# A change to a kernel

A Trainium2 kernel in raw Bass. Each change is traced through the code before it is run; then its result is given, and at the end why.

## The inputs

From the reference program:

~~~python
kernel_name = 'mk_gnn_preln_d4_gnn_r8_d1b5dc'
~~~

The reference program's inputs, by name, type and shape:

~~~text
x: float32 [384, 1024]
src: int32 [6144]
dst: int32 [6144]
edge_type_5: int32 [6144]
edge_type_8: int32 [6144]
edge_weight: float32 [6144]
L0_gnn_edge_type_weights: float32 [4]
L0_gnn_wq: float32 [1024, 1024]
L0_gnn_bq: float32 [1024]
L0_gnn_wk: float32 [1024, 1024]
L0_gnn_bk: float32 [1024]
L0_gnn_wv: float32 [1024, 1024]
L0_gnn_bv: float32 [1024]
L0_gnn_wiq: float32 [1024, 1024]
L0_gnn_biq: float32 [1024]
L0_gnn_wik: float32 [1024, 1024]
L0_gnn_bik: float32 [1024]
L0_gnn_wiv: float32 [1024, 1024]
L0_gnn_biv: float32 [1024]
L0_gnn_wo: float32 [1024, 1024]
L0_gnn_bo: float32 [1024]
L1_gnn_weight: float32 [8, 1024, 1024]
L1_gnn_root: float32 [1024, 1024]
L1_gnn_bias: float32 [1024]
L1_gnn_w_gate: float32 [2048, 1024]
L1_gnn_b_gate: float32 [1024]
L2_gnn_W_self0: float32 [1024, 1024]
L2_gnn_W_neigh0: float32 [1024, 1024]
L2_gnn_b0: float32 [1024]
L2_gnn_W_self1: float32 [1024, 1024]
L2_gnn_W_neigh1: float32 [1024, 1024]
L2_gnn_b1: float32 [1024]
L3_gnn_bias: float32 [1024]
~~~

## The kernel

This version passes the check below. Parts that the changes do not touch are left out, as marked.

~~~python
from contextlib import ExitStack
import concourse.bass as bass
from concourse import mybir
ALU = mybir.AluOpType
ACT = mybir.ActivationFunctionType
AX = mybir.AxisListType
F32 = mybir.dt.float32
F32R = mybir.dt.float32r
I32 = mybir.dt.int32
P = 128
RING = 4
EPS = 1e-5
MASKED = -1e30
def need(eng, sem, value):
    if not (isinstance(value, int) and value <= 0):
        eng.wait_ge(sem, value)
# ... lines 17 to 23 left out
def build(nc, x, src, dst, et5, et8, ew, etw, wq, bq, wk, bk, wv, bv, wiq, biq, wik, bik, wiv, biv,
          wo, bo, rel_w, root, bias1, w_gate, b_gate, w_self0, w_neigh0, b0, w_self1, w_neigh1, b1,
          bias3, out):
    N, D = x.shape
    E = src.shape[0]
    R = rel_w.shape[0]
    H = 16
    DH = D // H
    NT = N // P
    KT = D // P
    EC = E // P
    HALF = D // 2
# ... lines 36 to 42 left out
    with ctx:
        def sb(name, shape, dt, scope=ctx):
            return scope.enter_context(nc.sbuf_tensor(name, shape, dt))
        def sem(name):
            return ctx.enter_context(nc.semaphore(name))
        xres = sb("xres", [P, NT, D], F32)
        ident = sb("ident", [P, P], F32)
        ones_r = sb("ones_r", [P, P], F32R)
        total_r = sb("total_r", [P, NT, N], F32R)
        mask = sb("mask", [P, NT, N], F32)
        with ExitStack() as scope:
            sc_more = sb("sc_more", [P, 2, NT, N], F32, scope)
        rel_r = sb("rel_r", [P, 2, NT, N], F32R)
# ... lines 56 to 74 left out
        mv = sb("mv", [P, NT, 2], F32)
        std = sb("std", [P, NT, 1], F32)
        rstd = sb("rstd", [P, NT, 1], F32)
        shift = sb("shift", [P, NT, 1], F32)
# ... lines 79 to 85 left out
        whi_row = [w[:, :, :].rearrange("p k n -> p (k n)") for w in whi]
        wlo_row = [w[:, :, :].rearrange("p k n -> p (k n)") for w in wlo]
# ... lines 88 to 90 left out
            h0 = sb("h0", [P, NT, D], F32, scope)
# ... lines 92 to 113 left out
        with ExitStack() as scope:
            h = sb("h", [P, NT, D], F32, scope)
            h_row = [sb(f"h_row_{s}", [P, NT, D], F32R, scope) for s in ("hi", "lo")]
# ... lines 117 to 123 stand in the diff
        tanh_u = rows_b[:, :, :].rearrange("p r c -> p (r c)").rearrange("p (t d) -> p t d", t=NT)
        u_t = [a[:, :, :].rearrange("p t d -> p (t d)").rearrange("p (k n) -> p k n", k=KT)
# ... lines 126 to 132 left out
        ps = ctx.enter_context(nc.psum_tensor("ps", [P, 8, 512], F32))
        names = """x_in edges_in etw_in bcol_in brow_in out_stored
# ... lines 135 to 144 left out
            probs_turned pt_hi pt_lo pv_done spread_made spread_read pair_made pair_hi pair_lo last_lo
            y_evacuated y_turned y_added
# ... lines 147 to 153 stand in the diff
        mask_scattered = [sem(f"mask_scattered{q}") for q in range(GROUP)]
        counts_added = [sem(f"counts_added{q}") for q in range(GROUP)]
        weights_added = [sem(f"weights_added{q}") for q in range(GROUP)]
        rel_in = [sem(f"rel_in{i}") for i in range(2)]
# ... lines 158 to 160 left out
        T_ROOT = 7 * KT
        T_REL = T_ROOT + KT
        T_GX = T_REL + R * KT
        T_GU = T_GX + KT
        T_S0 = T_GU + KT
        T_N0 = T_S0 + KT
        T_S1 = T_N0 + KT
        T_N1 = T_S1 + KT
        T_END = T_N1 + KT
        W_CREDIT = RING
# ... lines 171 to 181 stand in the diff
            return (g * (KT // RING) + (j // RING + 1)) * 16 + (PIECES - 1) * 16 * (T_WO // RING)
# ... lines 183 to 187 left out
        def others(c):
            g = c // GROUP % (CHUNKS // GROUP)
            return slice(GROUP * P * g, GROUP * P * (g + 1)), slice(P * (GROUP - 1 - c % GROUP),
# ... lines 191 to 196 stand in the diff
        @block.sync
        def _(sp_):
            x_rows = x.rearrange("(t p) d -> p t d", p=P)
            for nt in range(NT):
                sp_.dma_start(xres[:, nt, :], x_rows[:, nt, :]).then_inc(x_part[nt], 16)
# ... lines 202 to 301 left out
            load(T_GX, lambda i: w_gate[bass.ds(i * P + D, P), :], KT // RING)
            load(T_GU, rows(w_gate), KT // RING)
            landed(sp_, weights_added, EC)
# ... lines 305 to 318 stand in the diff
            def turn_edges():
                pe.wait_ge(S["edge_rows"], 1)
                for f in range(4):
                    mm = pe.transpose(ps[:, 0, EC * f:EC * f + EC], e_row[:, f, :], ident[0:EC, 0:EC])
                mm.then_inc(S["edges_turned"], 1)
            def turn(y, source, f):
                need(pe, S["turn_lo"], y - 1)
# ... lines 326 to 331 stand in the diff
                if j >= 2:
                    pe.wait_ge(S["w_lo"], g * KT + (j - 1))
                for k in range(KT):
                    mm = pe.transpose(ps[:, 4 - 2 * (j % 2) + k // 4, P * (k % 4):P * (k % 4) + P],
                                      raw[j % RING][:, P * k:P * k + P], ident[:, :])
                mm.then_inc(S["weight_turned"], 1)
            def column_tile(g, j, a, ready=None):
                pe.wait_ge(S["w_lo"], g * KT + (j + 1))
                i = 0
                for k in range(KT):
                    if ready:
                        ready(k)
                    for stationary, moving in ((whi, 0), (whi, 1), (wlo, 0)):
                        mm = pe.matmul(ps[:, j % 2, 0:N], stationary[j % RING][:, k, :],
# ... lines 346 to 488 left out
            def row_tile(t, slot, stationary, k, nt, first=False, last=False):
                for a, weight in ((0, whi_row), (0, wlo_row), (1, whi_row)):
                    for f in range(2):
                        mm = pe.matmul(ps[:, 2 * nt + f, :], stationary[a][:, k, P * nt:P * nt + P],
                                       weight[slot][:, HALF * f:HALF * f + HALF],
                                       start=first and a == 0 and weight is whi_row,
                                       stop=last and a == 1, skip_group_check=True)
                return mm
            def row_block(t, slot, stationary, k, first=False, bank_free=None):
                pe.wait_ge(S["w_lo"], t + 1)
                for nt in range(NT):
                    if bank_free:
                        bank_free(nt)
                    mm = row_tile(t, slot, stationary, k, nt, first)
                mm.then_inc(S["w_used"], 1)
            def last_two_blocks(t, one, two, two_ready):
                pe.wait_ge(S["w_lo"], t + 2)
                row_tile(t, (KT - 2) % RING, *one, 0)
                row_tile(t, (KT - 2) % RING, *one, 1)
                two_ready()
                for nt in range(NT):
                    if nt == NT - 1:
                        mm = row_tile(t, (KT - 2) % RING, *one, nt)
# ... lines 512 to 522 stand in the diff
                if k:
                    pe.wait_ge(S["agg_read"], q * (KT + 1) + k)
                i = 0
                for s in range(NT):
                    for a in range(2):
                        mm = pe.matmul(ps[:, 7 - k % 2, 0:N], h_row[a][:, s, P * k:P * k + P],
                                       edges[:, s, :], start=i == 0, stop=i == 2 * NT - 1)
                        i += 1
                mm.then_inc(S["agg_ready"], 1)
            def aggregated(q, k):
                pe.wait_ge(S["mean_hi"], q * KT + (k + 1))
# ... lines 534 to 551 stand in the diff
                        sum_edges(q, edges, k + 1)
                    elif not last:
                        start_relation(q + 1, following, ready,
                                       lambda: pe.wait_ge(S["agg_read"], (q + 1) * (KT + 1)))
# ... lines 556 to 581 stand in the diff
                         counts_in(pair * 2 + 2, 0))
            relation(R - 2, T_REL + (R - 2) * KT, slots[0], False, slots[1], counts_in(R - 1, 1))
            relation(R - 1, T_REL + (R - 1) * KT, slots[1], True)
            pe.wait_ge(S["agg_read"], R * (KT + 1))
            for k in range(KT):
# ... lines 587 to 618 stand in the diff
                act.dma_start(e_in[:, f, :], field.rearrange("(c p) -> c p", p=P)).then_inc(S["edges_in"], 16)
# ... lines 620 to 622 left out
            def norm_std(n, nt):
                act.wait_ge(S["var_ready"], NT * n + nt + 1)
                act.activation(std[:, nt, :], mv[:, nt, 1:2], ACT.Sqrt, bias=epsc[:, 0:1]).then_inc(S["std_ready"], 1)
            def norm_relu(n, nt, target, parts):
                act.wait_ge(S["shift_ready"], NT * n + nt + 1)
                for part in parts:
                    act.activation(target[:, nt, part], xres[:, nt, part], ACT.Relu, bias=shift[:, nt, :],
                                   scale=rstd[:, nt, :]).then_inc(S["h_ready"], 1)
# ... lines 631 to 649 stand in the diff
                               xres[:, nt, :].rearrange("p (b f i) -> p b f i", f=KT, b=4)[:, :, k0:k1],
                               ACT.Relu, bias=shift[:, nt, :], scale=rstd[:, nt, :]).then_inc(S["h_ready"], 1)
# ... lines 652 to 656 left out
            HALVES = [slice(0, HALF), slice(HALF, D)]
# ... lines 658 to 673 left out
            def row_high_at(t):
                row_high(t, t % RING, use_of_slot(t // KT, t % KT))
# ... lines 676 to 785 left out
            def row_parts(n):
                for nt in range(NT):
                    act.wait_ge(S["h_ready"], H_ALL[n + 1])
                    if n == 1:
                        act.wait_ge(S["w_used"], T_S0 + W_CREDIT)
                    if n == 2:
                        act.wait_ge(S["agg_ready"], (KT + 1) * (R + 1))
# ... lines 793 to 806 stand in the diff
                    if isinstance(t0, int):
                        if t0 + k + 2 < T_END:
                            row_high_at(t0 + k + 2)
                    else:
                        row_high(t0 + (k + 2), (k + 2) % RING, use_of_slot(q + T_REL // KT, k + 2))
                    if k < KT - 1:
                        act.wait_ge(S["w_used"], t0 + (k + W_CREDIT))
                        mean_high(q, k + 1)
# ... lines 815 to 822 stand in the diff
            relation(R - 1, T_REL + (R - 1) * KT, True)
            for k in range(KT):
                row_high_at(T_GX + k + 2)
                turned_high(Y_U + k, u_t[0][:, k, :])
                if k == 0:
                    bias_row(b_gate, "u_ready", 2 * NT)
# ... lines 829 to 856 stand in the diff
            dve.sem_inc(S["w_used"], W_CREDIT)
# ... lines 858 to 862 left out
            def half_stats(nt, f):
                dve.bn_stats(stats[:, nt, f, :], xres[:, nt, HALF * f:HALF * f + HALF]).then_inc(S["half_stats_made"], 1)
            def var_of(n, nt):
                dve.wait_ge(S["half_stats_made"], 2 * NT * n + (NT + nt + 1 if n == 1 else 2 * nt + 2))
                dve.bn_aggr(mv[:, nt, :], stats[:, nt, :, :].rearrange("p a b -> p (a b)")).then_inc(S["var_ready"], 1)
            def norm_stats(n, nt):
                half_stats(nt, 0)
                half_stats(nt, 1)
                var_of(n, nt)
# ... lines 872 to 885 stand in the diff
            for nt in range(NT):
# ... lines 887 to 902 left out
            def meet(n):
# ... lines 904 to 908 left out
                cols, later = others(c)
# ... lines 910 to 914 left out
                    dve.sem_inc(S["rows_free"], 1)
# ... lines 916 to 921 stand in the diff
                dve.transpose(wt[j % 2], raw[j % RING][:, :]).then_inc(S["tile_turned"], 1)
            def tile_low(g, j):
                dve.wait_ge(S["w_hi"], g * KT + (j + 1))
                dve.tensor_tensor(wlo[j % RING][:, :, :].rearrange("p f (c o) -> p f c o", c=4), wt_tiles[j % 2],
                                  whi[j % RING][:, :, :].bitcast(F32).rearrange("p f (c o) -> p f c o", c=4),
                                  ALU.subtract).then_inc(S["w_lo"], 1)
# ... lines 928 to 965 left out
            def row_low(t, slot):
                dve.wait_ge(S["w_hi"], t + 1)
                dve.tensor_tensor(wlo_row[slot], raw[slot][:, :], whi_row[slot].bitcast(F32), ALU.subtract)\
                   .then_inc(S["w_lo"], 1)
# ... lines 970 to 1067 left out
            for j in range(KT):
# ... lines 1069 to 1074 left out
                if 4 < j:
                    dve.wait_ge(S["y_added"], KT // 2)
                    half_stats(j - 5, 0)
            add_y(KT - 1)
            dve.wait_ge(S["y_added"], KT)
# ... lines 1080 to 1098 stand in the diff
                c = r * CHUNKS + j
                if j == 0:
# ... lines 1101 to 1104 left out
                cols, _ = others(j)
# ... lines 1106 to 1111 left out
            def relation(q, t0, last, i=None):
                for k in range(KT):
                    if not isinstance(t0, int) or t0 + k + 2 < T_END:
                        row_low(t0 + (k + 2), (k + 2) % RING)
                    if k < KT - 1:
                        read_sums(q, k + 1)
                    if i is not None and k < CHUNKS:
                        sum_weights(q, i, k)
# ... lines 1120 to 1145 stand in the diff
                        dve.tensor_tensor(target[:, nt, half], ps[:, 2 * nt + f, :], brow[:, half], ALU.add)\
                           .then_inc(S[done], 1)
            dve.wait_ge(S["brow_in"], 16)
            add_bias(0, T_GX - 1, u, "u_ready")
# ... lines 1150 to 1206 stand in the diff
                dve.tensor_tensor(u[:, nt, 0:N], u[:, nt, 0:N], ps[:, nt, 0:N], ALU.add).then_inc(S["out_done"], 1)
        @block.gpsimd
        def _(pool):
            link = Chain(pool, S["pool_chain"])
            pool.memset(ident[:, :], 0.0).then_inc(S["ident_made"], 1)
# ... lines 1212 to 1284 left out
            def row_parts(n):
                for nt in range(NT):
                    pool.wait_ge(S["row_hi"], NT * n + nt + 1)
                    pool.tensor_tensor(h_row[1][:, nt, :], h[:, nt, :], h_row[0][:, nt, :].bitcast(F32), ALU.subtract)\
# ... lines 1289 to 1295 stand in the diff
                    pool.wait_ge(S["total_made"], r * NT + nt + 1)
                else:
                    pool.wait_ge(S["total_made"], NT)
                pool.wait_ge(rel_in[r % 2], 16 * (r // 2 + 1))
                pool.tensor_tensor(total_r[:, nt, :], total_r[:, nt, :].bitcast(F32),
                                   rel_r[:, r % 2, nt, :].bitcast(F32), ALU.add).then_inc(S["total_made"], 1)
            def add_weights(c):
# ... lines 1303 to 1306 left out
                    landed(pool, weights_added, c)
# ... lines 1308 to 1314 stand in the diff
            mean_low(0, 0)
            for r in range(R):
                for k in range(KT):
                    if r < R - 1 or k < KT - 1:
                        mean_low(r, k + 1)
                    if k < NT:
# ... lines 1321 to 1326 stand in the diff
            for nt in range(NT):
# ... lines 1328 to 1330 left out
                pool.tensor_tensor(xres[:, nt, :], xres[:, nt, :], h[:, nt, :], ALU.add).then_inc(S["gate_sum"], 1)
# ... lines 1332 to 1343 left out
                pool.tensor_tensor(u[:, nt, :], xres[:, nt, :], brow[:, :], ALU.add).then_inc(S["out_based"], 1)
# ... lines 1345 to 1366 left out
~~~

## The check

Each version is built for the chip and then run in the instruction-level simulator with its race detector on. The run must end, and the outputs must be finite and agree with the reference within bounds. A version can fail by a data race, a semaphore race, a deadlock, NaN or inf, wrong values, a read of memory that it has not written, or a refusal by the build. The simulator fills memory that was never written with NaN and refuses most reads of bytes that still belong to an earlier tile. The race detector takes semaphore waits and drains, with what follows from them, as order. Queue order serves between TensorE's matmuls and transposes, except in the row-tile case below; on another engine it does not order a compute instruction's write after an earlier compute instruction's read, whatever the distance. It also counts as data races, when nothing orders them, two engines on one PSUM bank and 32-partition quadrant, reads included; two matmuls from different row tiles of one tiling mode into one bank and quadrant; and two Pool instructions in which different Q7 cores both read or both write the same 16 partitions, the cores being counted from each operand's start partition. A wait on an engine's compute instruction covers its earlier compute instructions. Most reads of SBUF or PSUM bytes last written under another tensor's name are refused, padding included.

## Change 1, to the kernel above

~~~diff
--- before.py
+++ after.py
@@ -117,7 +117,7 @@
             h_t = [sb(f"h_t_{s}", [P, KT, N], F32R, scope) for s in ("hi", "lo")]
             mean_f = sb("mean_f", [P, 2, N], F32, scope)
             mean = [sb(f"mean_{s}", [P, 2, N], F32R, scope) for s in ("hi", "lo")]
-            cnt = sb("cnt", [P, N], F32, scope)
+            planes = sb("planes", [P, N], F32R, scope)
             inv = sb("inv", [P, N], F32, scope)
             u = sb("u", [P, NT, D], F32, scope)
             w3 = [sb(f"w3_{s}", [P, NT, N], F32R, scope) for s in ("hi", "lo")]
@@ -147,7 +147,7 @@
             row_hi row_lo agg_ready agg_read mean_hi mean_lo
             u_ready u_tanh gate_sum gate_product x_gated
             mid_ready x_based x_done w3_hi w3_lo out_based out_psum out_done
-            vec_chain pool_chain sum_ready inv_made held_vec held_pool""".split()
+            vec_chain pool_chain sum_ready half_ready planes_made inv_made held_vec held_pool""".split()
         S = {n: sem(n) for n in names}
         raw_in = [sem(f"raw_in{i}") for i in range(RING)]
         rows_in = [sem(f"rows_in{i}") for i in range(RING)]
@@ -171,11 +171,12 @@
         O_CREDIT = 2
         S_CREDIT = 2
         PAIR_AFTER = (17, 19, 21, 25, 27, 29)
-        Y_H1, Y_U, Y_H2, Y_MID, Y_H3 = (KT * n for n in range(5))
+        FIRST = KT // 2
+        TURNS = NT + KT - FIRST
+        Y_H1, Y_U, Y_H2, Y_MID, Y_H3 = 0, TURNS, TURNS + KT, 2 * TURNS + KT, 3 * TURNS + KT
         START = ((0, 0, KT), (1, 0, KT), (2, 0, KT // 2), (2, KT // 2, KT))
         def start_block(nt, k0, k1):
             return ps[:, 2 + 2 * nt + k0 // 4:2 + 2 * nt + k1 // 4, :].rearrange("p b (k n) -> p (b k) n", n=P)
-        H_FIRST = (3, 7, 13, 21, 25)
         H_ALL = (4, 10, 16, 22, 25)
         KEY, REL_KEY, KEY_T, TYPE = range(4)
         def use_of_slot(g, j):
@@ -191,6 +192,14 @@
                                                                     P * (2 * GROUP - 1 - c % GROUP))
         def score_bank(pair, nt):
             return 2 * (nt % 2) if pair else 4 - 2 * (nt % 2)
+        def place_of_mean(q, k):
+            return k % 3 if isinstance(q, int) and q >= R else k % 2
+        def sums_of(q, k):
+            i = place_of_mean(q, k)
+            return mean_f[:, i, :] if i < 2 else sc_more[:, 0, 0, :]
+        def mean_of(q, k, a):
+            i = place_of_mean(q, k)
+            return mean[a][:, i:i + 1, :] if i < 2 else rel_r[:, 0, 1 + a:2 + a, :]
         def hold(eng):
             eng.sem_inc(S["held_vec"] if eng is nc.vector else S["held_pool"], 1)
         block = ctx.enter_context(nc.Block())
@@ -305,14 +314,12 @@
             sp_.dma_start(mask[:, :, :], plane(weight_d, 0)).then_inc(S["weight_in"], 16)
             for t0, w in ((T_S0, w_self0), (T_N0, w_neigh0), (T_S1, w_self1), (T_N1, w_neigh1)):
                 load(t0, rows(w), KT // RING)
-            for nt in range(NT):
-                sp_.wait_ge(S["out_based"], nt + 1)
-                sp_.dma_start(out.rearrange("(t p) d -> p t d", p=P)[:, nt, N:D],
-                              u[:, nt, N:D]).then_inc(S["out_stored"], 16)
-            for nt in range(NT):
-                sp_.wait_ge(S["out_done"], nt + 1)
-                sp_.dma_start(out.rearrange("(t p) d -> p t d", p=P)[:, nt, 0:N],
-                              u[:, nt, 0:N]).then_inc(S["out_stored"], 16)
+            out_rows = out.rearrange("(t p) d -> p t d", p=P)
+            for signal, nt, cols in (("out_based", 0, slice(N, D)), ("out_based", 1, slice(N, D)),
+                                     ("out_done", 0, slice(0, N)), ("out_based", 2, slice(N, D)),
+                                     ("out_done", 1, slice(0, N)), ("out_done", 2, slice(0, N))):
+                sp_.wait_ge(S[signal], nt + 1)
+                sp_.dma_start(out_rows[:, nt, cols], u[:, nt, cols]).then_inc(S["out_stored"], 16)
             sp_.wait_ge(S["out_stored"], 16 * 2 * NT)
         @block.tensor
         def _(pe):
@@ -326,6 +333,12 @@
                 for nt in range(NT):
                     mm = pe.transpose(ps[:, 6 + y % 2, P * nt:P * nt + P],
                                       source[:, nt, P * f:P * f + P], ident[:, :])
+                mm.then_inc(S["turned"], 1)
+            def turn_tile(y, source, nt, blocks=FIRST):
+                need(pe, S["turn_lo"], y - 1)
+                for k in range(blocks):
+                    mm = pe.transpose(ps[:, 6 + y % 2, P * k:P * k + P],
+                                      source[:, nt, P * k:P * k + P], ident[:, :])
                 mm.then_inc(S["turned"], 1)
             def turn_weight(g, j):
                 pe.wait_ge(raw_in[j % RING], use_of_slot(g, j))
@@ -512,11 +525,36 @@
                         mm.then_inc(S["w_used"], 1)
                     mm = row_tile(t + 1, (KT - 1) % RING, *two, nt, last=True)
                     mm.then_inc(S["sum_ready" if nt < NT - 1 else "w_used"], 1)
+            def node_by_node(t, blocks, between, halves=False):
+                for nt in range(NT):
+                    if halves and nt == NT - 1:
+                        for f in range(2):
+                            for t_k, stationary, k, ready in blocks:
+                                for a, weight in ((0, whi_row), (0, wlo_row), (1, whi_row)):
+                                    mm = pe.matmul(ps[:, 2 * nt + f, :], stationary[a][:, k, P * nt:P * nt + P],
+                                                   weight[t_k % RING][:, HALF * f:HALF * f + HALF], start=False,
+                                                   stop=t_k == t + len(blocks) - 1 and a == 1, skip_group_check=True)
+                                if f:
+                                    mm.then_inc(S["w_used"], 1)
+                            if f == 0:
+                                mm.then_inc(S["half_ready"], 1)
+                                between(nt, 0)
+                        return
+                    for n, (t_k, stationary, k, ready) in enumerate(blocks):
+                        if nt == 0:
+                            pe.wait_ge(S["w_lo"], t_k + 1)
+                            ready()
+                        mm = row_tile(t_k, t_k % RING, stationary, k, nt, last=n == len(blocks) - 1)
+                        if nt == NT - 1:
+                            mm.then_inc(S["w_used"], 1)
+                            between(nt, n)
+                    if nt < NT - 1:
+                        mm.then_inc(S["sum_ready"], 1)
             def start_relation(q, edges, ready, a6):
                 a6()
                 ready()
-                for s in range(NT):
-                    mm = pe.matmul(ps[:, 6, 0:N], ones_r[:, :], edges[:, s, :], start=s == 0, stop=s == NT - 1)
+                pe.wait_ge(S["planes_made"], R + 1 if isinstance(q, int) and q > R else q + 1)
+                mm = pe.matmul(ps[:, 6, 0:N], ones_r[:, :], planes[:, :], start=True, stop=True)
                 mm.then_inc(S["agg_ready"], 1)
                 sum_edges(q, edges, 0)
             def sum_edges(q, edges, k):
@@ -534,18 +572,37 @@
                 pe.wait_ge(S["mean_lo"], q * KT + (k + 2))
             def counts_in(r, i):
                 return lambda: pe.wait_ge(rel_in[i], 16 * (r // 2 + 1) if isinstance(r, int) else r * 8 + 16 - 8 * i)
-            def own_product(t0, y0, source, q, edges, ready, first_free=None):
-                for k in range(KT):
-                    if k == 2:
-                        pe.wait_ge(S["h_ready"], H_ALL[max(q - R + 1, 0) + 1])
+            def own_product(t0, y0, source, q, edges, ready, ahead):
+                h0 = H_ALL[max(q - R + 1, 0)]
+                rest = y0 + NT - FIRST
+                units = {(0, -1): 0, (1, -1): 1, (2, -1): 2}
+                if ahead:
+                    units = {(0, 1): 1, (1, 2): 2} if ahead == 1 else {(0, 1): 2}
+                def unit(nt):
+                    pe.wait_ge(S["h_ready"], h0 + nt + 1)
+                    turn_tile(y0 + nt, source, nt)
+                for nt in range(NT):
+                    if (nt, -1) in units:
+                        unit(units[nt, -1])
+                    pe.wait_ge(S["turn_lo"], y0 + nt + 1)
+                    for k in range(FIRST):
+                        pe.wait_ge(S["w_lo"], t0 + k + 1)
+                        mm = row_tile(t0 + k, k % RING, h_t, k, nt, first=k == 0)
+                        if nt == NT - 1:
+                            mm.then_inc(S["w_used"], 1)
+                        if (nt, k) in units:
+                            unit(units[nt, k])
+                        if nt == NT - 1 and k % 2 == 0:
+                            pe.wait_ge(S["h_ready"], H_ALL[max(q - R + 1, 0) + 1])
+                            turn(rest + FIRST + k // 2, source, FIRST + k // 2)
+                for k in range(FIRST, KT):
                     if k == KT - 1:
                         pe.wait_ge(S["row_lo"], (q - R + 1) * NT + NT if q >= R else NT)
-                        start_relation(q, edges, ready, lambda: pe.wait_ge(S["turn_lo"], y0 + KT))
-                    pe.wait_ge(S["turn_lo"], y0 + k + 1)
-                    row_block(t0 + k, k % RING, h_t, k, first=k == 0,
-                              bank_free=first_free if k == 0 else None)
+                        start_relation(q, edges, ready, lambda: pe.wait_ge(S["turn_lo"], rest + KT))
+                    pe.wait_ge(S["turn_lo"], rest + k + 1)
+                    row_block(t0 + k, k % RING, h_t, k)
                     if k + 2 < KT:
-                        turn(y0 + k + 2, source, k + 2)
+                        turn(rest + k + 2, source, k + 2)
             def relation(q, t0, edges, last, following=None, ready=None):
                 for k in range(KT):
                     if k < KT - 1:
@@ -556,26 +613,25 @@
                     if not last or k < KT - 1:
                         aggregated(q, k)
                     if not last or k < KT - 2:
-                        row_block(t0 + k, k % RING, [m_pair(k, a) for a in range(2)], 0)
+                        row_block(t0 + k, k % RING, [mean_of(q, k, a) for a in range(2)], 0)
                 if last:
-                    last_two_blocks(t0 + KT - 2, *[([m_pair(k, a) for a in range(2)], 0)
+                    last_two_blocks(t0 + KT - 2, *[([mean_of(q, k, a) for a in range(2)], 0)
                                                    for k in (KT - 2, KT - 1)],
                                     lambda: aggregated(q, KT - 1))
-            def m_pair(k, a):
-                return mean[a][:, k % 2:k % 2 + 1, :]
-            def begin(q):
-                y0 = (Y_H1, Y_H2, Y_MID)[q]
-                pe.wait_ge(S["h_ready"], H_FIRST[q + 1])
-                if q == 0:
-                    pe.wait_ge(S["y_added"], KT)
-                else:
-                    pe.wait_ge(S["agg_read"], (KT + 1) * (R + q - 1))
-                turn(y0, h, 0)
-                turn(y0 + 1, h, 1)
-                return y0
-            y0 = begin(0)
+            def last_relation(q, t0, edges, between, halves=False):
+                def block(k):
+                    return t0 + k, [mean_of(q, k, a) for a in range(2)], 0, lambda: aggregated(q, k)
+                for k in range(KT - 3):
+                    sum_edges(q, edges, k + 1)
+                    if k == KT - 4:
+                        sum_edges(q, edges, k + 2)
+                    aggregated(q, k)
+                    row_block(t0 + k, k % RING, [mean_of(q, k, a) for a in range(2)], 0)
+                sum_edges(q, edges, KT - 1)
+                node_by_node(t0 + KT - 3, [block(k) for k in range(KT - 3, KT)], between, halves)
             slots = [rel_r[:, i, :, :] for i in range(2)]
-            own_product(T_ROOT, y0, h, 0, slots[0], counts_in(0, 0))
+            pe.wait_ge(S["y_added"], KT)
+            own_product(T_ROOT, Y_H1, h, 0, slots[0], counts_in(0, 0), 0)
             with pe.Fori(0, R // 2 - 1) as pair:
                 relation(pair * 2, T_REL + pair * 2 * KT, slots[0], False, slots[1], counts_in(pair * 2 + 1, 1))
                 relation(pair * 2 + 1, T_REL + pair * 2 * KT + KT, slots[1], False, slots[0],
@@ -587,32 +643,44 @@
                 row_block(T_GX + k, k % RING, h_t, k, first=k == 0,
                           bank_free=(lambda nt: pe.wait_ge(S["u_ready"], 2 * nt + 2)) if k == 0 else None)
                 turn(Y_U + k, u, k)
-            for k in range(KT):
+            for k in range(FIRST):
                 pe.wait_ge(S["turn_lo"], Y_U + k + 1)
-                if k < KT - 2:
-                    row_block(T_GU + k, k % RING, u_t, k)
-            last_two_blocks(T_GU + KT - 2, (u_t, KT - 2), (u_t, KT - 1), lambda: None)
-            y0 = begin(1)
+                row_block(T_GU + k, k % RING, u_t, k)
+            def first_of(q, y0, at):
+                def between(nt, n):
+                    if (nt, n) in at:
+                        if at[nt, n] == 0:
+                            pe.wait_ge(S["agg_read"], (KT + 1) * (R + q - 1))
+                        pe.wait_ge(S["h_ready"], H_ALL[q] + at[nt, n] + 1)
+                        turn_tile(y0 + at[nt, n], h, at[nt, n])
+                return between
+            def turned_u(k):
+                return lambda: pe.wait_ge(S["turn_lo"], Y_U + k + 1)
+            node_by_node(T_GU + FIRST, [(T_GU + k, u_t, k, turned_u(k)) for k in range(FIRST, KT)],
+                         first_of(1, Y_H2, {(NT - 1, 1): 0}))
             pe.wait_ge(S["total_made"], NT * (R + 1))
-            own_product(T_S0, y0, h, R, total_r, lambda: None)
-            relation(R, T_N0, total_r, True)
-            y0 = begin(2)
-            own_product(T_S1, y0, h, R + 1, total_r, lambda: None)
-            relation(R + 1, T_N1, total_r, True)
-            pe.wait_ge(S["h_ready"], H_ALL[4])
-            pe.wait_ge(S["agg_read"], (KT + 1) * (R + 2))
-            for f in range(NT):
-                turn(Y_H3 + f, h, f)
-            pe.wait_ge(S["turn_lo"], Y_H3 + NT)
+            own_product(T_S0, Y_H2, h, R, total_r, lambda: None, 1)
+            last_relation(R, T_N0, total_r, first_of(2, Y_MID, {(NT - 1, 0): 0, (NT - 1, 1): 1}))
+            own_product(T_S1, Y_MID, h, R + 1, total_r, lambda: None, 2)
+            def first_turned(nt, n):
+                pe.wait_ge(S["agg_read"], (KT + 1) * (R + 2))
+                pe.wait_ge(S["h_ready"], H_ALL[3] + 1)
+                turn_tile(Y_H3, h, 0, NT)
+            last_relation(R + 1, T_N1, total_r, first_turned, True)
+            pe.wait_ge(S["h_ready"], H_ALL[3] + 2)
+            turn_tile(Y_H3 + 1, h, 1, NT)
             pe.wait_ge(S["w3_lo"], 1)
             for nt in range(NT):
-                i = 0
-                for k in range(NT):
-                    for a, w in ((0, 0), (0, 1), (1, 0)):
+                for a, w in ((0, 0), (0, 1), (1, 0)):
+                    if w == 0:
+                        pe.wait_ge(S["turn_lo" if a else "turn_hi"], Y_H3 + nt + 1)
+                    for k in range(NT):
                         mm = pe.matmul(ps[:, nt, 0:N], h_t[a][:, k, P * nt:P * nt + P], w3[w][:, k, :],
-                                       start=i == 0, stop=i == 3 * NT - 1)
-                        i += 1
+                                       start=k == 0 and a == w, stop=k == NT - 1 and a == 1)
                 mm.then_inc(S["out_psum"], 1)
+                if nt == 0:
+                    pe.wait_ge(S["h_ready"], H_ALL[3] + 3)
+                    turn_tile(Y_H3 + 2, h, 2, NT)
         @block.scalar
         def _(act):
             for f, field in enumerate((src, dst, et8, et5)):
@@ -631,19 +699,11 @@
             def turned_high(y, target):
                 act.wait_ge(S["turned"], y + 1)
                 act.activation(target, ps[:, 6 + y % 2, 0:N], ACT.Copy).then_inc(S["turn_hi"], 1)
-            def layer_norm(n, target, parts, y0=None):
-                norm_std(n, 0)
-                norm_relu(n, 0, target, parts[:1])
-                norm_std(n, 1)
-                norm_std(n, 2)
-                for nt in range(1, NT):
-                    norm_relu(n, nt, target, parts[:1])
-                if len(parts) > 1:
-                    norm_relu(n, 0, target, parts[1:])
-                    turned_high(y0, h_t[0][:, 0, :])
-                    norm_relu(n, 1, target, parts[1:])
-                    turned_high(y0 + 1, h_t[0][:, 1, :])
-                    norm_relu(n, 2, target, parts[1:])
+            def tile_turned_high(y, nt, blocks=FIRST):
+                act.wait_ge(S["turned"], y + 1)
+                act.activation(h_t[0][:, 0:blocks, P * nt:P * nt + P],
+                               ps[:, 6 + y % 2, 0:P * blocks].rearrange("p (k n) -> p k n", n=P), ACT.Copy)\
+                   .then_inc(S["turn_hi"], 1)
             def norm_relu_0(nt, k0, k1):
                 act.wait_ge(S["shift_ready"], nt + 1)
                 act.activation(h0[:, nt, :].rearrange("p (f b i) -> p b f i", f=KT, b=4)[:, :, k0:k1],
@@ -793,14 +853,16 @@
                     act.activation(h_row[0][:, nt, :], h[:, nt, :], ACT.Copy).then_inc(S["row_hi"], 1)
             def mean_high(q, k):
                 act.wait_ge(S["agg_read"], q * (KT + 1) + (k + 2))
-                act.activation(mean[0][:, k % 2, :], mean_f[:, k % 2, :], ACT.Copy).then_inc(S["mean_hi"], 1)
+                act.activation(mean_of(q, k, 0)[:, 0, :], sums_of(q, k), ACT.Copy).then_inc(S["mean_hi"], 1)
             def own_product(n, t0, q):
-                for k in range(KT):
-                    row_high_at(t0 + k + 2)
-                    if k + 2 < KT:
-                        turned_high((Y_H1, Y_H2, Y_MID)[n] + k + 2, h_t[0][:, k + 2, :])
-                    if k == 1:
+                rest = (Y_H1, Y_H2, Y_MID)[n] + NT - FIRST
+                for k in range(FIRST, KT):
+                    turned_high(rest + k, h_t[0][:, k, :])
+                    row_high_at(t0 + k)
+                    if k == FIRST + 1:
                         row_parts(n)
+                row_high_at(t0 + KT)
+                row_high_at(t0 + KT + 1)
                 mean_high(q, 0)
             def relation(q, t0, last, more=True):
                 for k in range(KT):
@@ -815,8 +877,29 @@
                 if not last:
                     act.wait_ge(S["w_used"], t0 + (KT - 1 + W_CREDIT))
                     mean_high(q + 1, 0)
+            def last_relation(q, t0, more):
+                for k in range(KT - 1):
+                    if k < KT - 2:
+                        row_high_at(t0 + k + 2)
+                    act.wait_ge(S["w_used"], t0 + (k - 1 + W_CREDIT))
+                    mean_high(q, k + 1)
+                if more:
+                    row_high_at(t0 + KT)
             bias_row(bias1, "y_turned", KT)
-            layer_norm(1, h, HALVES, Y_H1)
+            FIRST_HALF, SECOND_HALF = HALVES[:1], HALVES[1:]
+            norm_std(1, 0)
+            norm_relu(1, 0, h, FIRST_HALF)
+            norm_std(1, 1)
+            norm_std(1, 2)
+            tile_turned_high(Y_H1, 0)
+            row_high_at(T_ROOT + 2)
+            norm_relu(1, 1, h, FIRST_HALF)
+            row_high_at(T_ROOT + 3)
+            tile_turned_high(Y_H1 + 1, 1)
+            norm_relu(1, 2, h, FIRST_HALF)
+            tile_turned_high(Y_H1 + 2, 2)
+            for nt in range(NT):
+                norm_relu(1, nt, h, SECOND_HALF)
             own_product(0, T_ROOT, 0)
             with act.Fori(0, R - 1) as r:
                 relation(r, T_REL + r * KT, False)
@@ -829,28 +912,57 @@
                     act.wait_ge(S["weight_sums"], EC + S_CREDIT)
                 elif k <= NT:
                     act.activation(tanh_u[:, k - 1, :], u[:, k - 1, :], ACT.Tanh).then_inc(S["u_tanh"], 1)
-            for k in range(KT):
+            for k in range(KT - 2):
                 row_high_at(T_GU + k + 2)
             bias_row(b0, "gate_sum", NT)
-            layer_norm(2, h, HALVES, Y_H2)
+            norm_std(2, 0)
+            norm_relu(2, 0, h, FIRST_HALF)
+            row_high_at(T_S0)
+            row_high_at(T_S0 + 1)
+            tile_turned_high(Y_H2, 0)
+            row_high_at(T_S0 + 2)
+            norm_std(2, 1)
+            row_high_at(T_S0 + 3)
+            norm_relu(2, 1, h, FIRST_HALF)
+            tile_turned_high(Y_H2 + 1, 1)
+            norm_std(2, 2)
+            norm_relu(2, 2, h, FIRST_HALF)
+            tile_turned_high(Y_H2 + 2, 2)
+            for nt in range(NT):
+                norm_relu(2, nt, h, SECOND_HALF)
             own_product(1, T_S0, R)
-            relation(R, T_N0, True)
+            last_relation(R, T_N0, True)
+            def mid_relu(nt, f):
+                half = HALVES[f]
+                act.wait_ge(S["mid_ready"], 2 * nt + f + 1)
+                act.activation(h[:, nt, half], h[:, nt, half], ACT.Relu).then_inc(S["h_ready"], 1)
+            mid_relu(0, 0)
+            mid_relu(1, 0)
+            tile_turned_high(Y_MID, 0)
+            row_high_at(T_S1 + 1)
+            row_high_at(T_S1 + 2)
+            tile_turned_high(Y_MID + 1, 1)
+            mid_relu(2, 0)
+            row_high_at(T_S1 + 3)
+            tile_turned_high(Y_MID + 2, 2)
             for nt in range(NT):
-                for f in range(2):
-                    half = slice(HALF * f, HALF * f + HALF)
-                    act.wait_ge(S["mid_ready"], 2 * nt + f + 1)
-                    act.activation(h[:, nt, half], h[:, nt, half], ACT.Relu).then_inc(S["h_ready"], 1)
+                mid_relu(nt, 1)
             bias_row(b1, "mid_ready", 2 * NT)
-            turned_high(Y_MID, h_t[0][:, 0, :])
-            turned_high(Y_MID + 1, h_t[0][:, 1, :])
             own_product(2, T_S1, R + 1)
             act.wait_ge(S["weight_in"], 16)
             act.activation(w3[0][:, :, :], mask[:, :, :], ACT.Copy).then_inc(S["w3_hi"], 1)
-            relation(R + 1, T_N1, True)
+            last_relation(R + 1, T_N1, False)
             bias_row(bias3, "x_based", NT)
-            layer_norm(3, h, [slice(0, N)])
-            for f in range(NT):
-                turned_high(Y_H3 + f, h_t[0][:, f, :])
+            FIRST_THIRD = [slice(0, N)]
+            norm_std(3, 0)
+            norm_relu(3, 0, h, FIRST_THIRD)
+            tile_turned_high(Y_H3, 0, NT)
+            norm_std(3, 1)
+            norm_relu(3, 1, h, FIRST_THIRD)
+            tile_turned_high(Y_H3 + 1, 1, NT)
+            norm_std(3, 2)
+            norm_relu(3, 2, h, FIRST_THIRD)
+            tile_turned_high(Y_H3 + 2, 2, NT)
         @block.vector
         def _(dve):
             link = Chain(dve, S["vec_chain"])
@@ -872,14 +984,8 @@
             def norm_shift(n, nt):
                 dve.wait_ge(S["std_ready"], NT * n + nt + 1)
                 link(dve.reciprocal(rstd[:, nt, :], std[:, nt, :]))
-                dve.scalar_tensor_tensor(shift[:, nt, :], mv[:, nt, 0:1], -1.0, rstd[:, nt, :], ALU.mult, ALU.mult)\
+                dve.tensor_scalar(shift[:, nt, :], mv[:, nt, 0:1], rstd[:, nt, :], -1.0, ALU.mult, ALU.mult)\
                    .then_inc(S["shift_ready"], 1)
-            def layer_norm(n, complete):
-                complete(0, lambda: None)
-                complete(1, lambda: norm_shift(n, 0))
-                complete(2, lambda: None)
-                norm_shift(n, 1)
-                norm_shift(n, 2)
             def start_stats(nt):
                 dve.wait_ge(x_part[nt], 16)
                 norm_stats(0, nt)
@@ -916,6 +1022,12 @@
             def turned_low(y, target, hi):
                 dve.wait_ge(S["turn_hi"], y + 1)
                 dve.tensor_tensor(target, ps[:, 6 + y % 2, 0:N], hi.bitcast(F32), ALU.subtract).then_inc(S["turn_lo"], 1)
+            def tile_turned_low(y, nt, blocks=FIRST):
+                dve.wait_ge(S["turn_hi"], y + 1)
+                cols = slice(P * nt, P * nt + P)
+                dve.tensor_tensor(h_t[1][:, 0:blocks, cols],
+                                  ps[:, 6 + y % 2, 0:P * blocks].rearrange("p (k n) -> p k n", n=P),
+                                  h_t[0][:, 0:blocks, cols].bitcast(F32), ALU.subtract).then_inc(S["turn_lo"], 1)
             def turn_tile(g, j):
                 need(dve, S["w_lo"], g * KT + (j - 1))
                 dve.wait_ge(raw_in[j % RING], use_in_pieces(g, j))
@@ -1080,19 +1192,24 @@
             def read_sums(q, k):
                 dve.wait_ge(S["agg_ready"], q * (KT + 1) + (k + 2))
                 need(dve, S["mean_lo"], q * KT + k)
-                dve.tensor_tensor(mean_f[:, k % 2, :], ps[:, 7 - k % 2, 0:N], inv[:, :], ALU.mult)\
+                dve.tensor_tensor(sums_of(q, k), ps[:, 7 - k % 2, 0:N], inv[:, :], ALU.mult)\
                    .then_inc(S["agg_read"], 1)
             def read_counts(q):
                 dve.wait_ge(S["agg_ready"], q * (KT + 1) + 1)
-                dve.tensor_scalar(cnt[:, :], ps[:, 6, 0:N], 1.0, None, ALU.max).then_inc(S["agg_read"], 1)
+                need(dve, S["agg_read"], q * (KT + 1))
+                dve.tensor_scalar(inv[:, :], ps[:, 6, 0:N], 1.0, None, ALU.max).then_inc(S["agg_read"], 1)
                 dve.wait_ge(S["agg_read"], q * (KT + 1) + 1)
-                dve.reciprocal(inv[:, :], cnt[:, :]).then_inc(S["inv_made"], 1)
+                dve.reciprocal(inv[:, :], inv[:, :]).then_inc(S["inv_made"], 1)
                 dve.wait_ge(S["inv_made"], q + 1)
+            def low_at(t):
+                row_low(t, t % RING)
             def own_product(n, t0, q):
-                for k in range(KT):
-                    row_low(t0 + k + 2, (k + 2) % RING)
-                    if k + 2 < KT:
-                        turned_low((Y_H1, Y_H2, Y_MID)[n] + k + 2, h_t[1][:, k + 2, :], h_t[0][:, k + 2, :])
+                rest = (Y_H1, Y_H2, Y_MID)[n] + NT - FIRST
+                for k in range(FIRST, KT):
+                    turned_low(rest + k, h_t[1][:, k, :], h_t[0][:, k, :])
+                    low_at(t0 + k)
+                low_at(t0 + KT)
+                low_at(t0 + KT + 1)
                 read_counts(q)
                 read_sums(q, 0)
             def sum_weights(r, i, j):
@@ -1120,26 +1237,40 @@
                 if not last:
                     read_counts(q + 1)
                     read_sums(q + 1, 0)
+            def last_relation(q, t0, more):
+                for k in range(KT - 1):
+                    if k < KT - 2:
+                        low_at(t0 + k + 2)
+                    read_sums(q, k + 1)
+                if more:
+                    low_at(t0 + KT)
             def sum_of(n, t_last, nt):
                 if nt < NT - 1:
                     dve.wait_ge(S["sum_ready"], (NT - 1) * n + nt + 1)
                 else:
                     dve.wait_ge(S["w_used"], t_last + 1 + W_CREDIT)
-            def second_half(nt, meanwhile):
-                half_stats(nt, 1)
-                meanwhile()
-                var_of(1, nt)
-            layer_norm(1, second_half)
-            turned_low(Y_H1, h_t[1][:, 0, :], h_t[0][:, 0, :])
-            turned_low(Y_H1 + 1, h_t[1][:, 1, :], h_t[0][:, 1, :])
+            half_stats(0, 1)
+            var_of(1, 0)
+            half_stats(1, 1)
+            norm_shift(1, 0)
+            var_of(1, 1)
+            half_stats(2, 1)
+            var_of(1, 2)
+            norm_shift(1, 1)
+            norm_shift(1, 2)
+            tile_turned_low(Y_H1, 0)
+            low_at(T_ROOT + 2)
+            low_at(T_ROOT + 3)
+            tile_turned_low(Y_H1 + 1, 1)
+            tile_turned_low(Y_H1 + 2, 2)
             own_product(0, T_ROOT, 0)
             with dve.Fori(0, R // 2 - 1) as pair:
                 relation(pair * 2, T_REL + pair * 2 * KT, False, 0)
                 relation(pair * 2 + 1, T_REL + pair * 2 * KT + KT, False, 1)
             relation(R - 2, T_REL + (R - 2) * KT, False, 0)
             relation(R - 1, T_REL + (R - 1) * KT, True, 1)
-            def add_bias(n, t_last, target, done):
-                for nt in range(NT):
+            def add_bias(n, t_last, target, done, tiles=range(NT)):
+                for nt in tiles:
                     sum_of(n, t_last, nt)
                     for f in range(2):
                         half = slice(HALF * f, HALF * f + HALF)
@@ -1150,57 +1281,88 @@
             for k in range(KT):
                 row_low(T_GX + k + 2, (k + 2) % RING)
                 turned_low(Y_U + k, u_t[1][:, k, :], u_t[0][:, k, :])
-            for k in range(KT):
-                row_low(T_GU + k + 2, (k + 2) % RING)
-            def gated(nt):
+            for k in range(KT - 2):
+                low_at(T_GU + k + 2)
+            def gate_of(nt):
                 sum_of(1, T_S0 - 1, nt)
                 dve.wait_ge(S["gate_sum"], nt + 1)
                 for f in range(2):
                     half = slice(HALF * f, HALF * f + HALF)
                     dve.tensor_tensor(h[:, nt, half], ps[:, 2 * nt + f, :], tanh_u[:, nt, half], ALU.mult)\
                        .then_inc(S["gate_product"], 1)
+            def add_gated(nt):
                 for f in range(2):
                     half = slice(HALF * f, HALF * f + HALF)
                     dve.wait_ge(S["gate_product"], 2 * nt + f + 1)
                     dve.tensor_tensor(xres[:, nt, half], xres[:, nt, half], h[:, nt, half], ALU.add)\
                        .then_inc(S["x_gated"], 1)
-            def gated_stats(nt, meanwhile):
+            def gated_stats(nt):
                 for f in range(2):
                     dve.wait_ge(S["x_gated"], 2 * nt + f + 1)
                     half_stats(nt, f)
-                meanwhile()
                 var_of(2, nt)
-            for nt in range(NT):
-                gated(nt)
-            layer_norm(2, gated_stats)
-            turned_low(Y_H2, h_t[1][:, 0, :], h_t[0][:, 0, :])
-            turned_low(Y_H2 + 1, h_t[1][:, 1, :], h_t[0][:, 1, :])
+            gate_of(0)
+            add_gated(0)
+            gated_stats(0)
+            norm_shift(2, 0)
+            gate_of(1)
+            add_gated(1)
+            low_at(T_S0)
+            tile_turned_low(Y_H2, 0)
+            gated_stats(1)
+            low_at(T_S0 + 1)
+            norm_shift(2, 1)
+            low_at(T_S0 + 2)
+            low_at(T_S0 + 3)
+            gate_of(2)
+            tile_turned_low(Y_H2 + 1, 1)
+            add_gated(2)
+            gated_stats(2)
+            norm_shift(2, 2)
+            tile_turned_low(Y_H2 + 2, 2)
             own_product(1, T_S0, R)
-            relation(R, T_N0, True)
+            last_relation(R, T_N0, True)
             dve.wait_ge(S["brow_in"], 16 * 3)
-            add_bias(2, T_S1 - 1, h, "mid_ready")
-            turned_low(Y_MID, h_t[1][:, 0, :], h_t[0][:, 0, :])
-            turned_low(Y_MID + 1, h_t[1][:, 1, :], h_t[0][:, 1, :])
+            add_bias(2, T_S1 - 1, h, "mid_ready", (0, 1))
+            tile_turned_low(Y_MID, 0)
+            low_at(T_S1 + 1)
+            low_at(T_S1 + 2)
+            tile_turned_low(Y_MID + 1, 1)
+            add_bias(2, T_S1 - 1, h, "mid_ready", (2,))
+            low_at(T_S1 + 3)
+            tile_turned_low(Y_MID + 2, 2)
             own_product(2, T_S1, R + 1)
             dve.wait_ge(S["w3_hi"], 1)
             dve.tensor_tensor(w3[1][:, :, :], mask[:, :, :], w3[0][:, :, :].bitcast(F32), ALU.subtract)\
                .then_inc(S["w3_lo"], 1)
-            relation(R + 1, T_N1, True)
+            last_relation(R + 1, T_N1, False)
             dve.wait_ge(S["x_based"], NT)
-            def summed(nt, meanwhile):
+            def add_half(nt, f):
+                half = slice(HALF * f, HALF * f + HALF)
+                dve.tensor_tensor(xres[:, nt, half], xres[:, nt, half], ps[:, 2 * nt + f, :], ALU.add)\
+                   .then_inc(S["x_done"], 1)
+            def summed(nt):
                 sum_of(3, T_END - 1, nt)
                 for f in range(2):
-                    half = slice(HALF * f, HALF * f + HALF)
-                    dve.tensor_tensor(xres[:, nt, half], xres[:, nt, half], ps[:, 2 * nt + f, :], ALU.add)\
-                       .then_inc(S["x_done"], 1)
-                meanwhile()
+                    add_half(nt, f)
                 for f in range(2):
                     dve.wait_ge(S["x_done"], 2 * nt + f + 1)
                     half_stats(nt, f)
                 var_of(3, nt)
-            layer_norm(3, summed)
-            for f in range(NT):
-                turned_low(Y_H3 + f, h_t[1][:, f, :], h_t[0][:, f, :])
+            summed(0)
+            norm_shift(3, 0)
+            summed(1)
+            tile_turned_low(Y_H3, 0, NT)
+            norm_shift(3, 1)
+            for f, (signal, value) in enumerate((("half_ready", 1), ("w_used", T_END + W_CREDIT))):
+                dve.wait_ge(S[signal], value)
+                add_half(NT - 1, f)
+                dve.wait_ge(S["x_done"], 2 * NT - 1 + f)
+                half_stats(NT - 1, f)
+            var_of(3, NT - 1)
+            tile_turned_low(Y_H3 + 1, 1, NT)
+            norm_shift(3, NT - 1)
+            tile_turned_low(Y_H3 + 2, 2, NT)
             for nt in range(NT):
                 dve.wait_ge(S["out_psum"], nt + 1)
                 dve.wait_ge(S["out_based"], nt + 1)
@@ -1289,7 +1451,7 @@
                         .then_inc(S["row_lo"], 1)
             def mean_low(q, k):
                 pool.wait_ge(S["mean_hi"], q * KT + (k + 1))
-                pool.tensor_tensor(mean[1][:, k % 2, :], mean_f[:, k % 2, :], mean[0][:, k % 2, :].bitcast(F32),
+                pool.tensor_tensor(mean_of(q, k, 1)[:, 0, :], sums_of(q, k), mean_of(q, k, 0)[:, 0, :].bitcast(F32),
                                    ALU.subtract).then_inc(S["mean_lo"], 1)
             def count_in(r, nt):
                 if r:
@@ -1308,7 +1470,15 @@
                 pool.indirect_dma_start(weight_d, bass.IndirectOffsetOnAxis(ap=cell[:, 2, c:c + 1], axis=0),
                                         weight_sum[:, c:c + 1], None, compute_op=ALU.add)\
                     .then_inc(weights_added[c % GROUP], 16)
+            def sum_planes(q, counts):
+                if q:
+                    pool.wait_ge(S["agg_ready"], (q - 1) * (KT + 1) + 1)
+                link(pool.tensor_tensor(planes[:, :], counts[:, 0, :].bitcast(F32), counts[:, 1, :].bitcast(F32), ALU.add))
+                pool.tensor_tensor(planes[:, :], planes[:, :].bitcast(F32), counts[:, 2, :].bitcast(F32), ALU.add)\
+                    .then_inc(S["planes_made"], 1)
             row_parts(0)
+            pool.wait_ge(rel_in[0], 16)
+            sum_planes(0, rel_r[:, 0, :, :])
             for nt in range(NT):
                 pool.sem_inc(S["total_made"], 1)
             pool.wait_ge(S["weights_zeroed"], 16)
@@ -1321,6 +1491,12 @@
                         count_in(r, k)
                     if k < CHUNKS:
                         add_weights(r * CHUNKS + k)
+                    if k == KT - 3 and r + 1 < R:
+                        pool.wait_ge(rel_in[(r + 1) % 2], 16 * ((r + 1) // 2 + 1))
+                        sum_planes(r + 1, rel_r[:, (r + 1) % 2, :, :])
+                    if k == KT - 3 and r + 1 == R:
+                        pool.wait_ge(S["total_made"], NT * (R + 1))
+                        sum_planes(R, total_r)
             for nt in range(NT):
                 link(pool.tensor_tensor(xres[:, nt, :], xres[:, nt, :], h[:, nt, :], ALU.add))
             pool.wait_ge(S["brow_in"], 16 * 2)
~~~

### Trace

1. The diff in order:
- `cnt` (F32) becomes `planes` (F32R), same bytes.
- Semaphores `half_ready` and `planes_made` are added.
- The turn numbers `Y_*` change, `H_FIRST` goes, and `place_of_mean`, `sums_of` and `mean_of` add a third place in `sc_more`/`rel_r`.
- Sync: output stores are reordered.
- PE: `turn_tile`, `node_by_node`, one-matmul counts in bank 6, a tile-wise `own_product`, `last_relation`, and a final product in banks 0-2.
- ACT and DVE: `layer_norm` is unrolled, with tile turns and weight rounding interleaved. `read_counts` works in place in `inv`, and shift becomes a `tensor_scalar`.
- Pool: `sum_planes` is added and `mean_low` uses the places.

2. Sizes. `KT // RING` loads per ring slot, `HALF` as a full bank width and three node tiles fit KT=8, NT=3, N=384, HALF=512, with `H_ALL` = 4, 10, 16, 22, 25. FIRST=4 and TURNS=3+8-4=7. Y_H1=0 uses 0..6, Y_U=7 uses 7..14, Y_H2=15 uses 15..21, Y_MID=22 uses 22..28, Y_H3=29 uses 29..31. `rest = y0 - 1`, so `rest+4` = y0+3 follows the three tile turns. PE, ACT and DVE agree, with no gap.

3. Third place of the means. Does `sc_more` share bytes with `rel_r`? Its scope closes just before `rel_r` of the same shape, so an overlap is expected. The sums use plane (0,0) under `sc_more` for the write and both reads. The high and low parts use planes (0,1) and (0,2) under `rel_r`, written by ACT and Pool and read by PE. No read crosses names. The last edge use of slot 0 is relation R-2 on PE and `count_in(R-2)` on Pool. PE passes `total_made >= NT*(R+1)` before T_S0, and DVE's wait on `agg_ready` for (R,2) follows that. Closed.

4. Reuse of the places. ACT writes k+1 after `w_used >= t0+k-1+4`, which is block k-2 finished, the previous user under mod 3. For k=6 that is block t0+4, the last ordinary `row_block`, so the joint blocks 5,6,7 (places 2,0,1) do not need themselves. `aggregated` waits `q*KT+k+2` on `mean_lo`, which suggests one initial credit in unprinted lines. Even with that credit, `read_sums` at k waits for low part k-2, newer than k-3. At R-1 to R, place 0 was last used by k=6 and place 1 by k=7, both covered by waits R*KT and R*KT+1. R to R+1 gives places 0,1,2 after k=6,7,5. Safe.

5. Sums ahead in `last_relation`. PE issues sums 1..5, then 6 before block 4, and 7 before the joint blocks. Sum 6 waits for the read of sum 4, and DVE reaches that after `low_at(t0+5)`, which needs block t0+1 only. Sum 7 needs `low_at(t0+6)`, hence block t0+2. Mean 7 needs block 4. No cycle.

6. Planes. `sum_planes(q)` waits for `agg_ready >= (q-1)*9+1`, the count matmul of q-1, so overwriting is ordered. `link` separates the two Pool adds. The second add gives `planes_made`, and PE waits q+1, or R+1=9 for relation R+1, which uses the same total. Could Pool wait on PE's next relation? At r, k=5 it needs mean 6 and a weight add, while PE waits only at k=7. The read of slot r+1 precedes `count_in(r+1)` on Pool. The loader's own wait is left out; that later count is already a read it must respect. F32R operands match `ones_r`, and small integer counts lose nothing.

7. `inv` in place. The max waits for `agg_read >= q*9`, all earlier multiplies by `inv`. The reciprocal waits for the max, and `inv_made` guards use. The counts bank 6 is rewritten by sum 1 only after `agg_read >= q*9+1`.

8. `own_product` for ROOT. First-half `h_ready` is 5,6,7 and second-half 8..10. PE turns tiles 0,1,2 on 5,6,7, with `turn_lo` before each use. At nt=2, k=0 it waits for 10 and turns y=3, then y=4 at k=2, and y=5,6 in the block loop. ACT's `row_high_at(t0+4)` needs block 0's `w_used`, given at nt=2, k=0. DVE follows as turned 3, low 4, turned 4, low 5. This progresses.

9. GU into S0. At (2,1) PE waits for `h_ready` 11. DVE's `gate_of(0)` needs `sum_ready` 3, given after nt=0. T_S0 and T_S0+1 need blocks T_GU+4 and +5, whose increments precede `between`. DVE then meets `tile_turned_low(Y_H2,0)`, `gated_stats(1)` and `norm_shift(2,1)`; ACT has `norm_std(2,1)` after `row_high_at(T_S0+2)`, which needs T_GU+6 that PE runs after the turn. The turn of tile 1 sits after T_S0 and T_S0+1 on tile 0, both low parts ready. Tile 2's turn at (1,2) needs `gate_of(2)`, after `w_used = T_S0+4`. No loop.

10. PSUM reuse without `first_free`. In S0, banks 0,1 wait for `turn_lo` 16, after `gate_of(0)`. Banks 2..5 wait for 17 and 18, after all gates. In S1, turn 0 follows `add_bias` of tiles 0,1, and turn 2 follows that of tile 2. These waits close the question that removing `H_FIRST` opens.

11. N0 into S1. (2,0) needs `agg_read` 81 and `h_ready` 17; DVE has `sum_ready` 5 and 6 already. ACT's T_S1+1 and +2 need joint blocks 5 and 6, incremented before their turns. `add_bias(2)` needs T_S1+4, after PE passes the turn at (2,1), which needs only `h_ready` 18. ACT gives 17 and 18 first.

12. Banks 6,7. Each turn waits for `turn_lo >= y-1`, turn y-2 read. Y_MID in bank 6 and Y_H3 in bank 7 also wait for all sums read. `start_relation` waits for every turn.

13. End. With halves, bank 4 finishes and raises `half_ready` while PE goes on in bank 5, a different bank from DVE's read. `x_done` waits are 5 and 6, matching 2+2+1+1. The final product writes banks 0,1,2: turn 29 follows `summed(0)`, and bank 2's product at nt=2 follows `summed(1)`. The start flag is true only for k=0, a=w=0, so the other eight accumulate. The turn of tile 2 comes after nt=0, and ACT's `norm_relu(3,2)` depends only on the completed `w_used`, tile 1's turn and DVE's `norm_shift`. It progresses.

14. Old values. Does overwriting `h`, `h_t`, `mv` or `rstd` race? Every rewrite of `h_t[0]` follows ACT waits on later `w_used`, `h_t[1]` follows `turn_hi`, and norm scalars follow ACT results that DVE has waited on. The `tensor_scalar` takes a [P,1] fp32 pointer and an immediate, which the Trainium skill's VectorE page allows, and gives -mean*rstd. Stores wait for `out_based` or `out_done` per tile, and columns are disjoint.

15. Weighing. The riskiest access is the third mean place over `rel_r` slot 0. `pe.wait_ge(S["total_made"], NT * (R + 1))`, ACT's `w_used` wait at k-1 and consistent names close it. The interleaved waits show no cycle in the printed lines. The remaining doubt is in the unprinted Pool tail and loader. The forecast is a pass.

Verdict before the run: it passes the check (chance of passing: 77 in 100).

### Result

The version passed the check. It also gave the right result on a Trainium2 chip.

## Why change 1 passed

A near version deadlocked:

~~~text
DeadlockException: Deadlock detected!
simulate(): machine quiescent with 56 timeline(s) still parked — deadlock:
  core 0 I-3011: parked on SemWait { wait: SyncWait { sync_type: semaphore, id: 147, ant_name: Some("w_lo"), wait_mode: sem_ge_imm, wait_value: Some(59), wait_reg: None }, receive_overhead_ns: 29 }
  core 0 I-443: parked on SemWait { w
~~~

From that version to this one:

~~~diff
--- before.py
+++ after.py
@@ -893,10 +893,10 @@
             norm_std(1, 2)
             tile_turned_high(Y_H1, 0)
+            row_high_at(T_ROOT + 2)
             norm_relu(1, 1, h, FIRST_HALF)
+            row_high_at(T_ROOT + 3)
             tile_turned_high(Y_H1 + 1, 1)
             norm_relu(1, 2, h, FIRST_HALF)
-            row_high_at(T_ROOT + 2)
             tile_turned_high(Y_H1 + 2, 2)
-            row_high_at(T_ROOT + 3)
             for nt in range(NT):
                 norm_relu(1, nt, h, SECOND_HALF)
@@ -957,7 +957,7 @@
             norm_std(3, 0)
             norm_relu(3, 0, h, FIRST_THIRD)
+            tile_turned_high(Y_H3, 0, NT)
             norm_std(3, 1)
             norm_relu(3, 1, h, FIRST_THIRD)
-            tile_turned_high(Y_H3, 0, NT)
             tile_turned_high(Y_H3 + 1, 1, NT)
             norm_std(3, 2)
@@ -1260,8 +1260,8 @@
             norm_shift(1, 2)
             tile_turned_low(Y_H1, 0)
+            low_at(T_ROOT + 2)
+            low_at(T_ROOT + 3)
             tile_turned_low(Y_H1 + 1, 1)
-            low_at(T_ROOT + 2)
             tile_turned_low(Y_H1 + 2, 2)
-            low_at(T_ROOT + 3)
             own_product(0, T_ROOT, 0)
             with dve.Fori(0, R // 2 - 1) as pair:
~~~

The tightest place is `own_product` for the root weights. With KT = 8, T_ROOT is 56. With `ahead` 0, PE turns tile 1 only at `(1, -1)`, after all four blocks of tile 0. Block k = 2 of tile 0 waits for `w_lo` 56 + 2 + 1 = 59, and k = 3 for 60.

The passing version supplies both first. DVE runs `low_at(T_ROOT + 2)` and `low_at(T_ROOT + 3)` before `tile_turned_low(Y_H1 + 1, 1)`, and ACT rounds both rows before `tile_turned_high(Y_H1 + 1, 1)`.

The near version put `T_ROOT + 2` behind the tile 1 turn on both engines, and `T_ROOT + 3` behind tile 2's turn. PE waits for 59, DVE and ACT wait for tile 1's turn, and PE issues that turn only after the wait. The message's `w_lo` 59 fits PE's wait; it does not name the engine, so that is likely.

A later cycle also stood there by the code, not reached in the run. ACT's `norm_relu(3, 1, ...)` needed DVE's `norm_shift(3, 1)`, which follows `tile_turned_low(Y_H3, 0, NT)`, while ACT's `tile_turned_high(Y_H3, 0, NT)` came after that relu. The passing order puts the turn first.

The deciding rule is in the code: each engine's waits stand in program order, and these formed a cycle.

The trace in hindsight. The forecast was right. Step 8 should have decided the case, but it closed with "This progresses" after checking `turn_lo`, `h_ready` and the rows from `t0+4` on. It never set `w_lo` 59 and 60 on tile 0 against the placement of rows 58 and 59 on ACT and DVE, where the near version hung.

Step 13 says "It progresses" and orders tile 2, but does not pair ACT's turn of tile 0 with DVE's `norm_shift(3, 1)`. Steps 9 and 11 did such interleaving by hand for S0 and S1, and their numbers hold.

Step 4's initial `mean_lo` credit and step 6's loader wait rested on left-out lines; the pass settles both for the simulator. The chip run gave the right result.

To carry over. When a product is reordered tile by tile, write out for each block of the first tile the weight count it waits for, and check that the engines preparing those weights do so before they wait for a turn that the tensor engine issues later.
